# A change to a kernel

A Trainium2 kernel in raw Bass for eight cores. Each change is traced through the code before it is run; then its result is given, and at the end why.

## The inputs

From the reference program:

~~~python
kernel_name = 'mk_seq_postln_d1_jaxref_1024_518ee9'
def setup_inputs(seed: int = 0):
    np.random.seed(seed)
    _w = jnp.asarray
    def _L0_attn_setup():
        import jax, jax.numpy as jnp
        import numpy as np
        GAMMA = 0.9
        SCALE_BASE = 512.0
        def _xpos(x, downscale=False):
            B, L, D = x.shape
            half = D // 2
            scale_vec = (jnp.arange(0, D, 2, dtype=jnp.float32) + 0.4 * D) / (1.4 * D)
            power = jnp.arange(L, dtype=jnp.float32) / SCALE_BASE
            scale = scale_vec[None, :] ** power[:, None]
            if downscale:
                scale = 1.0 / scale
            inv_freq = 1.0 / 10000.0 ** (jnp.arange(half, dtype=jnp.float32) / half)
            sinusoid = jnp.arange(L, dtype=jnp.float32)[:, None] * inv_freq[None, :]
            sin = jnp.repeat(jnp.sin(sinusoid) * scale, 2, axis=-1)
            cos = jnp.repeat(jnp.cos(sinusoid) * scale, 2, axis=-1)
            x_even = x[..., 0::2]
            x_odd = x[..., 1::2]
            rot = jnp.stack((-x_odd, x_even), axis=-1).reshape(x.shape)
            return x * cos + rot * sin
        def _get_D(seq_len):
            n = jnp.arange(seq_len, dtype=jnp.float32)[:, None]
            m = jnp.arange(seq_len, dtype=jnp.float32)[None, :]
            D = GAMMA ** jnp.abs(n - m)
            return D
        key = jax.random.key(seed)
        k1, k2, k3, k4 = jax.random.split(key, 4)
        B, L, H, Dh = (8, 2048, 1024, 1024)
        X = jax.random.normal(k1, (B, L, H), dtype=jnp.float32)
        W_Q = jax.random.normal(k2, (H, Dh), dtype=jnp.float32) / H
        W_K = jax.random.normal(k3, (H, Dh), dtype=jnp.float32) / H
        W_V = jax.random.normal(k4, (H, Dh), dtype=jnp.float32) / H
        return {'X': X, 'W_Q': W_Q, 'W_K': W_K, 'W_V': W_V}
    _L0_attn_in = _L0_attn_setup()
    def _L0_ffn_setup():
        import jax, jax.numpy as jnp
        import numpy as np
        D_MODEL = 1024
        D_FF = 4096
        NUM_EXPERTS = 8
        TOP_K = 2
        BATCH = 4
        SEQ = 2048
        key = jax.random.key(seed)
        ks = jax.random.split(key, 8)
        s = 0.02
        x = jax.random.normal(ks[0], (BATCH, SEQ, D_MODEL), dtype=jnp.float32)
        router_w = jax.random.normal(ks[1], (D_MODEL, NUM_EXPERTS), dtype=jnp.float32) * s
        router_b = jnp.zeros((NUM_EXPERTS,), dtype=jnp.float32)
        W1 = jax.random.normal(ks[2], (NUM_EXPERTS, D_MODEL, D_FF), dtype=jnp.float32) * s
        b1 = jnp.zeros((NUM_EXPERTS, D_FF), dtype=jnp.float32)
        W2 = jax.random.normal(ks[3], (NUM_EXPERTS, D_FF, D_MODEL), dtype=jnp.float32) * s
        b2 = jnp.zeros((NUM_EXPERTS, D_MODEL), dtype=jnp.float32)
        return {'x': x, 'router_w': router_w, 'router_b': router_b, 'W1': W1, 'b1': b1, 'W2': W2, 'b2': b2}
    _L0_ffn_in = _L0_ffn_setup()
    _d = {
        "L0_attn_X": _L0_attn_in["X"],
        "L0_attn_W_Q": _L0_attn_in["W_Q"],
        "L0_attn_W_K": _L0_attn_in["W_K"],
        "L0_attn_W_V": _L0_attn_in["W_V"],
        "L0_ffn_router_w": _L0_ffn_in["router_w"],
        "L0_ffn_router_b": _L0_ffn_in["router_b"],
        "L0_ffn_W1": _L0_ffn_in["W1"],
        "L0_ffn_b1": _L0_ffn_in["b1"],
        "L0_ffn_W2": _L0_ffn_in["W2"],
        "L0_ffn_b2": _L0_ffn_in["b2"],
    }
    _x0 = _d["L0_attn_X"]
    _d["L0_attn_X"] = jax.random.normal(jax.random.fold_in(jax.random.key(seed), 1), (8, 4096, 1024), dtype=_x0.dtype)
    del _x0
    return _d
~~~

## The kernel

This version passes the check below. Parts that the changes do not touch are left out, as marked.

~~~python
import contextlib
import itertools
import numpy as np
import ml_dtypes
import concourse.bass as bass
import concourse.mybir as mybir
from concourse.bass_utils import run_bass_kernel_spmd
F32 = mybir.dt.float32
BF16 = mybir.dt.bfloat16
I32 = mybir.dt.int32
U32 = mybir.dt.uint32
AF = mybir.ActivationFunctionType
ALU = mybir.AluOpType
AX = mybir.AxisListType.X
L = 4096
D = 1024
DC = 8
TC = 32
NQ = 32
DFF = 4096
FC = 32
NE = 8
BAND = 384
GW = 2 * BAND + 128
TT = 256
NTILE = 2 * L // TT + NE - 1
SEG = L
NSLOT = NE * SEG + TT
FAR = 1048576.0
K_IOTA, K_THR, K_TILE, K_BASE, K_COL, K_TOK, K_ONE = 0, 8, 23, 62, 70, 72, 104
K_ALL = 112
GAMMA = 0.9
EPS = 1e-5
# ... lines 34 to 51 left out
    part = np.arange(128, dtype=np.float32)[:, None]
# ... lines 53 to 61 left out
def win_chunks(t):
    return max(0, t - BAND // 128), min(TC, t + 1 + BAND // 128)
class Steps:
    def __init__(self):
        self.n = 0
    def up(self):
        self.n += 1
        return self.n
def build():
    nc = bass.Bass("TRN2", target_bir_lowering=False)
    xt = nc.dram_tensor("xt", [D, L], F32, kind="ExternalInput").ap()
    xtok = nc.dram_tensor("xtok", [L, D], F32, kind="ExternalInput").ap()
    wq_d = nc.dram_tensor("wq", [128, DC * D], F32, kind="ExternalInput").ap()
    wk_d = nc.dram_tensor("wk", [4 * 128, 2048], F32, kind="ExternalInput").ap()
    wv_d = nc.dram_tensor("wv", [2 * 128, 4096], F32, kind="ExternalInput").ap()
    cq_d = nc.dram_tensor("cq", [512, L], F32, kind="ExternalInput").ap()
    sq_d = nc.dram_tensor("sq", [512, L], F32, kind="ExternalInput").ap()
    ck_d = nc.dram_tensor("ck", [512, L], F32, kind="ExternalInput").ap()
    sk_d = nc.dram_tensor("sk", [512, L], F32, kind="ExternalInput").ap()
    g_d = nc.dram_tensor("gband", [128, GW], F32, kind="ExternalInput").ap()
    sm_d = nc.dram_tensor("small", [128, 384], BF16, kind="ExternalInput").ap()
    k_d = nc.dram_tensor("consts", [128, K_ALL], F32, kind="ExternalInput").ap()
    empty_d = nc.dram_tensor("empty", [NSLOT, 4], I32, kind="ExternalInput").ap()
    rw_d = nc.dram_tensor("rw", [D, NE], F32, kind="ExternalInput").ap()
    rbb_d = nc.dram_tensor("rbb", [128, NE], F32, kind="ExternalInput").ap()
    wa_d = [nc.dram_tensor(f"wa{j}", [NE * 128, 2048], F32, kind="ExternalInput").ap() for j in range(4)]
    wf_d = [None] + [nc.dram_tensor(f"wf{j}", [NE * 128, 8192], F32, kind="ExternalInput").ap() for j in range(1, 8)]
    b1_d = nc.dram_tensor("b1", [NE * 128, FC], F32, kind="ExternalInput").ap()
    b2_d = nc.dram_tensor("b2", [NE, D], F32, kind="ExternalInput").ap()
    out_d = nc.dram_tensor("out", [L, D], F32, kind="ExternalOutput").ap()
    x2k_d = nc.dram_tensor("x2k_s", [L, D], BF16, kind="Internal").ap()
    slot_d = nc.dram_tensor("slot_s", [NSLOT, 4], I32, kind="Internal").ap()
    SB_BASE = 18432
    SB_LIMIT = 229376 - 256
    class Bump:
        def __init__(self, base):
            self.off = base
        def sb(self, name, shape, dtype):
            self.off = (self.off + 31) & ~31
            t = nc.alloc_sbuf_tensor_at(name, shape, dtype, offset=self.off)
            self.off += int(np.prod(shape[1:])) * (2 if dtype == BF16 else 4)
            assert self.off <= SB_LIMIT, (name, self.off)
            return t
    P = Bump(SB_BASE)
# ... lines 106 to 139 left out
    wix_s = P.sb("wix_s", [128, NTILE], I32)
# ... lines 141 to 146 left out
    A = Bump(persist_end)
# ... lines 148 to 150 left out
    Z = Bump(kv_end)
# ... lines 152 to 159 left out
    Z = Bump(kv_end)
# ... lines 161 to 171 left out
    rsc_s = Z.sb("rsc_s", [128, 1024], F32)
    pb_s = Z.sb("pb_s", [128, GW], BF16)
    pt_s = Z.sb("pt_s", [128, 7 * 128], BF16)
    g_s = Z.sb("g_s", [128, GW], F32)
    xr_s = [Z.sb(f"xr{i}", [128, D], F32) for i in range(2)]
    Z = Bump(persist_end)
    w2_s = [Z.sb(f"w2g{g}", [128, 8192], BF16) for g in range(4)]
    w1_s = [Z.sb(f"w1g{g}", [128, 8192], BF16) for g in range(4)]
    assert Z.off == kv_end
    xg_s = [Z.sb(f"xg{i}", [128, 2 * D], BF16) for i in range(3)]
    ag_s = Z.sb("ag_s", [128, 2 * D], F32)
    h_s = Z.sb("h_s", [128, FC * TT], BF16)
    xT_s = [Z.sb(f"xT{i}", [128, DC * TT], BF16) for i in range(2)]
    b2_s = Z.sb("b2_s", [128, D], F32)
    yv_s = Z.sb("yv_s", [128, 2 * D], F32)
    on_s = Z.sb("on_s", [128, 2 * D], F32)
    psA = nc.alloc_psum_tensor("psA", [128, 1024], F32)
    psA2 = nc.alloc_psum_tensor("psA2", [128, 1024], F32)
    psB = nc.alloc_psum_tensor("psB", [128, 1024], F32)
    psT = nc.alloc_psum_tensor("psT", [128, 1024], BF16)
    psC = nc.alloc_psum_tensor("psC", [128, 512], F32)
    stack = contextlib.ExitStack()
    sem = lambda name: stack.enter_context(nc.semaphore(name))
    with stack:
# ... lines 196 to 246 left out
        slix0_done = sem("slix0_done")
        zero_done = sem("zero_done")
        sl_ld = [sem(f"sl_ld{i}") for i in range(5)]
        xg_ld = [sem(f"xg_ld{i}") for i in range(3)]
        b1_ld = [sem(f"b1_ld{i}") for i in range(2)]
        b2_ld = sem("b2_ld")
        wa_ld = [sem(f"wa_ld{k}") for k in range(4)]
        w1_ld = [sem(f"w1_ld{g}") for g in range(4)]
        w2_ld = [sem(f"w2_ld{g}") for g in range(4)]
        ag_ld = sem("ag_ld")
        xT_ps = sem("xT_ps")
        xT_cp = sem("xT_cp")
        h_ps = sem("h_ps")
        h_done = sem("h_done")
        y_ps = sem("y_ps")
        w2_half = sem("w2_half")
        ab_done = sem("ab_done")
        yv_done = sem("yv_done")
# ... lines 265 to 269 left out
        def kv_order(tb):
            idx = range(4 * tb, 4 * tb + 4)
            if tb in (0, 7):
                return [("k", i) for i in idx] + [("v", i) for i in idx]
            return [(kind, i) for i in idx for kind in ("k", "v")]
        def sp_kv(e):
            for idx in range(32):
# ... lines 277 to 280 left out
                if idx == 0:
                    e.wait_ge(xsl_ld[0], 16)
                e.dma_start(out=cs_s[sl][:, 0:512], in_=ck_d[row, col]).then_inc(cs_ld[sl], 16)
                e.dma_start(out=cs_s[sl][:, 512:1024], in_=sk_d[row, col]).then_inc(cs_ld[sl], 16)
                if idx == 8:
                    e.dma_start(out=sm_s[:], in_=sm_d).then_inc(pre_ld, 16)
# ... lines 287 to 289 left out
        def sp_turns(e, t):
            sl = t % 2
            tok = slice(t * 128, (t + 1) * 128)
            if t >= 2:
                e.wait_ge(q_rot, 2 * (t - 1))
            e.dma_start(out=cqs_s[sl][:].rearrange("p (c n) -> p c n", n=128),
                        in_=cq_d.rearrange("(c p) n -> p c n", p=128)[:, :, tok]).then_inc(cqs_ld[sl], 16)
            e.dma_start(out=sqs_s[sl][:].rearrange("p (c n) -> p c n", n=128),
                        in_=sq_d.rearrange("(c p) n -> p c n", p=128)[:, :, tok]).then_inc(cqs_ld[sl], 16)
        def sp_rows(e, t):
            if t >= 2:
                e.wait_ge(v1_add, t - 1)
            e.dma_start(out=xr_s[t % 2][:], in_=xtok[t * 128:(t + 1) * 128, :]).then_inc(xr_ld[t % 2], 16)
# ... lines 303 to 323 left out
        def _(e):
            sp_kv(e)
            sp_attention(e)
            e.wait_ge(out_wr, 32 * NTILE)
        def pool_slab(e, tb):
            if tb >= 2:
                e.wait_ge(v_ps, 4 * (tb - 1))
                e.wait_ge(k_ps, 8 * (tb - 1))
            e.dma_start(out=xsl_s[tb % 2][:].rearrange("p (c n) -> p c n", n=512),
                        in_=xt.rearrange("(c p) n -> p c n", p=128)[:, :, tb * 512:(tb + 1) * 512]
                        ).then_inc(xsl_ld[tb % 2], 16)
        def pool_kv(e):
            pool_slab(e, 0)
            for i in range(4):
                e.dma_start(out=wk_s[i][:], in_=wk_d[i * 128:(i + 1) * 128, :]).then_inc(wk_ld[i], 16)
            for i in range(2):
                e.dma_start(out=wv_s[i][:], in_=wv_d[i * 128:(i + 1) * 128, :]).then_inc(wv_ld[i], 16)
            pool_slab(e, 1)
            e.dma_start(out=rwb_s[:].rearrange("p (c e) -> p c e", e=NE),
                        in_=rw_d.rearrange("(c p) e -> p c e", p=128)).then_inc(rw_ld, 16)
            for tb in range(2, 8):
                pool_slab(e, tb)
        bound = {}
        def pool_tile_load(e, t):
            if t >= 2:
                e.wait_ge(q_ps, t - 1)
            e.dma_start(out=xq_s[t % 2][:].rearrange("p (c n) -> p c n", n=128),
                        in_=xt.rearrange("(c p) n -> p c n", p=128)[:, :, t * 128:(t + 1) * 128]
                        ).then_inc(xq_ld[t % 2], 16)
        def pool_scatter(e, u):
            sl = u % 4
            e.wait_ge(si_done, u + 1)
            e.wait_ge(pay_done, u + 1)
            if u == 0:
                e.wait_ge(empty_wr, 16)
            for k in range(2):
                e.indirect_dma_start(slot_d, bass.IndirectOffsetOnAxis(si_s[sl][:, k:k + 1], 0),
                                     pay_s[sl][:, 4 * k:4 * k + 4], None).then_inc(slot_wr[sl], 16)
        def pool_attention(e):
# ... lines 363 to 368 left out
            for t in range(NQ + 3):
# ... lines 370 to 373 left out
                for g in range(3):
                    k = t - (8 * g + 12)
                    if 0 <= k < 4:
                        e.wait_ge(pv_ps, 8 * g + 11)
                        part = slice(k * 2048, (k + 1) * 2048)
                        if g == 0:
                            e.dma_start(out=w1_s[0][:, part], in_=wa_d[k][0:128, :]).then_inc(wa_ld[k], 16)
                        else:
                            e.dma_start(out=w1_s[g][:, part], in_=wf_d[g][0:128, part]).then_inc(w1_ld[g], 16)
                if t == NQ - 1:
                    e.wait_ge(q_ps, NQ)
                    for i in range(3):
                        z = e.memset(xg_s[i][:], 0.0)
                    z.then_inc(zero_done, 1)
                    e.wait_ge(s_ps, 4 * NQ)
                    for g in range(2):
                        e.dma_start(out=w2_s[g][:], in_=wf_d[4 + g][0:128, :]).then_inc(w2_ld[g], 16)
        def pool_slots(e, i):
            if i >= 5:
                e.wait_ge(out_wr, 32 * (i - 4))
            for h in range(2):
                at = slix0_s[:, h:h + 1] if i == 0 else slix_s[:, 2 * i + h:2 * i + h + 1]
                e.indirect_dma_start(sl_s[i % 5][:, 4 * h:4 * h + 4], None, slot_d,
                                     bass.IndirectOffsetOnAxis(at, 0)
                                     ).then_inc(sl_ld[i % 5], 16)
        def pool_tokens(e, i):
            e.wait_ge(sl_ld[i % 5], 32 * (i // 5 + 1))
            if i >= 3:
                e.wait_ge(xT_ps, 2 * (i - 2))
                e.wait_ge(ag_fill, 2 * (i - 2))
            for h in range(2):
                e.indirect_dma_start(xg_s[i % 3][:, h * D:(h + 1) * D], None, x2k_d,
                                     bass.IndirectOffsetOnAxis(sl_s[i % 5][:, 4 * h:4 * h + 1], 0),
                                     bounds_check=bound["token"], oob_is_err=False).then_inc(xg_ld[i % 3], 16)
        def pool_first_bias(e, i):
            if i >= 2:
                e.wait_ge(h_done, FC * (i - 1))
            e.indirect_dma_start(b1_s[i % 2][:], None, b1_d, bass.IndirectOffsetOnAxis(bix_s[:, i:i + 1], 0),
                                 bounds_check=bound["weight"], oob_is_err=False).then_inc(b1_ld[i % 2], 16)
        def pool_second_bias(e, i):
            if i >= 1:
                e.wait_ge(ab_done, 2 * i)
            e.indirect_dma_start(b2_s[:], None, b2_d, bass.IndirectOffsetOnAxis(eix_s[:, i:i + 1], 0),
                                 bounds_check=bound["expert"], oob_is_err=False).then_inc(b2_ld, 16)
        def pool_w1_quarter(e, i, k):
            e.wait_ge(h_ps, 16 * (i - 1) + k + 1)
            e.indirect_dma_start(w1_s[0][:, k * 2048:(k + 1) * 2048], None, wa_d[k],
                                 bass.IndirectOffsetOnAxis(wix_s[:, i:i + 1], 0),
                                 bounds_check=bound["weight"], oob_is_err=False).then_inc(wa_ld[k], 16)
        def pool_w1(e, i, g):
            e.wait_ge(h_ps, 16 * (i - 1) + 4 * g + 4)
            e.indirect_dma_start(w1_s[g][:], None, wf_d[g], bass.IndirectOffsetOnAxis(wix_s[:, i:i + 1], 0),
                                 bounds_check=bound["weight"], oob_is_err=False).then_inc(w1_ld[g], 16)
        def pool_w2(e, i, g):
            if g % 2 == 0:
                e.wait_ge(w2_half, 2 * (i - 1) + g // 2 + 1)
            else:
                e.wait_ge(y_ps, 4 * (i - 1) + g + 1)
            e.indirect_dma_start(w2_s[g][:], None, wf_d[4 + g], bass.IndirectOffsetOnAxis(wix_s[:, i:i + 1], 0),
                                 bounds_check=bound["weight"], oob_is_err=False).then_inc(w2_ld[g], 16)
        def pool_rows_out(e, i, h):
            e.wait_ge(out_done, 2 * i + h + 1)
            e.indirect_dma_start(out_d, bass.IndirectOffsetOnAxis(sl_s[i % 5][:, 4 * h:4 * h + 1], 0),
                                 on_s[:, h * D:(h + 1) * D], None,
                                 bounds_check=bound["token"], oob_is_err=False).then_inc(out_wr, 16)
        def pool_sums_in(e, i):
            if i >= 1:
                e.wait_ge(out_wr, 32 * i)
            for h in range(2):
                e.wait_ge(ag_fill, 2 * i + h + 1)
                e.indirect_dma_start(ag_s[:, h * D:(h + 1) * D], None, out_d,
                                     bass.IndirectOffsetOnAxis(sl_s[i % 5][:, 4 * h + 2:4 * h + 3], 0),
                                     bounds_check=bound["token"], oob_is_err=False).then_inc(ag_ld, 16)
        def pool_experts(e):
            e.wait_ge(slix0_done, 2)
# ... lines 449 to 452 left out
            e.wait_ge(zero_done, 1)
            bound["token"] = e.to_reg(L - 1)
            bound["weight"] = e.to_reg(NE * 128 - 1)
            bound["expert"] = e.to_reg(NE - 1)
            pool_slots(e, 0)
            pool_tokens(e, 0)
            e.wait_ge(slix_done, 2)
            pool_slots(e, 1)
            e.wait_ge(map_done, 3)
            pool_first_bias(e, 0)
            pool_tokens(e, 1)
            pool_slots(e, 2)
            e.wait_ge(pv_ps, NQ)
            e.dma_start(out=w1_s[3][:], in_=wf_d[3][0:128, :]).then_inc(w1_ld[3], 16)
            for g in range(2, 4):
                e.dma_start(out=w2_s[g][:], in_=wf_d[4 + g][0:128, :]).then_inc(w2_ld[g], 16)
            for i in range(NTILE):
                more = i + 1 < NTILE
                if i >= 1:
                    pool_w2(e, i, 3)
                if i + 2 < NTILE:
                    pool_tokens(e, i + 2)
                if more:
                    pool_first_bias(e, i + 1)
                    for k in range(4):
                        pool_w1_quarter(e, i + 1, k)
                if i >= 1:
                    pool_rows_out(e, i - 1, 0)
                    pool_rows_out(e, i - 1, 1)
                if more:
                    pool_w1(e, i + 1, 1)
                pool_second_bias(e, i)
                pool_sums_in(e, i)
                if more:
                    pool_w1(e, i + 1, 2)
                    pool_w1(e, i + 1, 3)
                if i + 3 < NTILE:
                    pool_slots(e, i + 3)
                if more:
                    for g in range(3):
                        pool_w2(e, i + 1, g)
            pool_rows_out(e, NTILE - 1, 0)
            pool_rows_out(e, NTILE - 1, 1)
        @block.gpsimd
        def _(e):
            pool_kv(e)
            pool_attention(e)
            pool_experts(e)
# ... lines 501 to 529 left out
        def pe_kv(e):
            for tb in range(8):
                e.wait_ge(xsl_ld[tb % 2], 16 * (tb // 2 + 1))
                for kind, idx in kv_order(tb):
                    if kind == "k":
                        pe_key(e, idx)
                    else:
                        pe_value(e, idx)
# ... lines 538 to 553 left out
        def pe_probs_transpose(e, t):
            lo, hi = win_chunks(t)
            e.wait_ge(pb_done, t + 1)
            if t == 0:
                e.wait_ge(pre_ld, 48)
            if t >= 2:
                e.wait_ge(x2t_cp, t - 1 if t < NQ - 1 else NQ - 1)
            for i in range(hi - lo):
                tr = e.transpose(psT[:, i * 128:(i + 1) * 128], pb_s[:, i * 128:(i + 1) * 128], id_s)
            tr.then_inc(pt_ps, 1)
        def pe_pv(e, t):
            lo, hi = win_chunks(t)
            e.wait_ge(q_free, min(t + 3, NQ))
            e.wait_ge(pt_cp, t + 1)
            for i in range(hi - lo):
                for nb in range(2):
                    mm = e.matmul(psB[:, nb * 512:(nb + 1) * 512], pt_s[:, i * 128:(i + 1) * 128],
                                  v_s[lo + i][:, nb * 512:(nb + 1) * 512],
                                  start=(i == 0), stop=(i == hi - lo - 1))
            mm.then_inc(pv_ps, 1)
# ... lines 574 to 590 left out
        def pe_x2_transpose(e, t):
            e.wait_ge(x2k_done, t + 1)
            e.wait_ge(pt_cp, min(t + 2, NQ) if t != NQ - 2 else NQ - 1)
            for c in range(DC):
                tr = e.transpose(psT[:, c * 128:(c + 1) * 128], x2k_t[t % 2][:, c * 128:(c + 1) * 128], id_s)
            tr.then_inc(x2_ps, 1)
        def pe_rank(e, u):
            e.wait_ge(oh_done, u + 1)
            e.wait_ge(lg_up, u + 1)
            if u >= 1:
                e.wait_ge(base_up, u)
            e.matmul(psC[:, 8:16], below_s, ohb_s[u % 4][:], start=True, stop=True)
            e.matmul(psC[:, 16:24], every_s, ohb_s[u % 4][:], start=True, stop=True).then_inc(rank_ps, 1)
        def pe_router(e, u):
            e.wait_ge(x2t_cp, u + 1)
            if u == 0:
                e.wait_ge(rw_ld, 16)
            if u >= 1:
                e.wait_ge(base_up, u)
            for di in range(DC):
                mm = e.matmul(psC[:, 0:NE], x2t_t[u % 2][:, di * 128:(di + 1) * 128],
                              rwb_s[:, di * NE:(di + 1) * NE], start=(di == 0), stop=(di == DC - 1))
            mm.then_inc(r_ps, 1)
# ... lines 614 to 641 left out
        def pe_tokens(e, i, h):
            e.wait_ge(xg_ld[i % 3], 32 * (i // 3 + 1))
            e.wait_ge(x2t_cp, NQ)
            if 2 * i + h >= 1:
                e.wait_ge(xT_cp, 2 * i + h)
            for c in range(DC):
                tr = e.transpose(psT[:, c * 128:(c + 1) * 128],
                                 xg_s[i % 3][:, h * D + c * 128:h * D + (c + 1) * 128], id_s)
            tr.then_inc(xT_ps, 1)
        def pe_first(e, i, g):
            if g >= 1:
                e.wait_ge(w1_ld[g], 16 * (i + 1) + (48 if g < 3 else 0))
            for k in range(4):
                if g == 0:
                    e.wait_ge(wa_ld[k], 16 * (i + 1))
                n = 16 * i + 4 * g + k
                ps = psA if n % 4 < 2 else psA2
                if n >= 4:
                    e.wait_ge(h_done, 2 * (n - 3))
                for b in range(2):
                    for di in range(DC):
                        mm = e.matmul(ps[:, (n % 2) * 512 + b * TT:(n % 2) * 512 + (b + 1) * TT],
                                      w1_s[g][:, k * 2048 + di * 256 + b * 128:k * 2048 + di * 256 + (b + 1) * 128],
                                      xT_s[i % 2][:, di * TT:(di + 1) * TT],
                                      start=(di == 0), stop=(di == DC - 1))
                mm.then_inc(h_ps, 1)
        def pe_second(e, i, nb, kh, h):
            c, g = 4 * i + 2 * nb + h, 2 * nb + kh
            if kh == 0 and c >= 2:
                e.wait_ge(yv_done, c - 1)
            if h == 0:
                e.wait_ge(w2_ld[g], 16 * (i + 1))
            for fc in range(16 * kh, 16 * kh + 16):
                if nb == 0 and h == 0:
                    e.wait_ge(h_done, FC * i + fc + 1)
                mm = e.matmul(psB[:, h * 512:(h + 1) * 512],
                              h_s[:, fc * TT + h * 128:fc * TT + (h + 1) * 128],
                              w2_s[g][:, (fc % 16) * 512:(fc % 16 + 1) * 512],
                              start=(fc == 0), stop=(fc == FC - 1))
            if kh == 1:
                mm.then_inc(y_ps, 1)
            elif h == 1:
                mm.then_inc(w2_half, 1)
        def pe_experts(e):
            e.wait_ge(exp_done, 4 * NQ)
# ... lines 687 to 700 left out
        def _(e):
            pe_kv(e)
            pe_attention(e)
            pe_experts(e)
        v = Steps()
        def dve_value(e, idx):
            ps = psA2 if idx % 2 == 0 else psB
            e.wait_ge(v_ps, idx + 1)
            e.tensor_copy(v_s[idx][:], ps[:]).then_inc(v_cp, 1)
        def dve_key(e, idx):
# ... lines 711 to 722 left out
            e.wait_ge(dve, v.up())
            e.tensor_sub(kt_s[pr][:, col], t1, t2).then_inc(k_rot, 1)
            e.wait_ge(k_rot, 2 * idx + 1)
            e.tensor_mul(t1, ko, Ct).then_inc(dve, 1)
            v.up()
            e.tensor_mul(t2, ke, St).then_inc(dve, 1)
            e.wait_ge(dve, v.up())
            e.tensor_add(kt_s[pr + 4][:, col], t1, t2).then_inc(k_rot, 1)
        def dve_kv(e):
            for tb in range(8):
                order = kv_order(tb)
                if tb in (0, 7):
                    order = [order[i] for i in (0, 1, 2, 4, 3, 5, 6, 7)]
                else:
                    order = [order[i ^ 1] for i in range(8)]
                for kind, idx in order:
                    if kind == "k":
                        dve_key(e, idx)
                    else:
                        dve_value(e, idx)
# ... lines 743 to 782 left out
        def dve_ln1(e, t):
            e.wait_ge(pv_ps, t + 1)
            e.wait_ge(xr_ld[t % 2], 16 * (t // 2 + 1))
            if t >= 1:
                e.wait_ge(x2k_done, t)
            e.tensor_add(v1_s[:], psB[:], xr_s[t % 2][:]).then_inc(v1_add, 1)
            e.wait_ge(v1_add, t + 1)
            dve_norm(e, v1_s[:], t, -0.5)
        def dve_max(e, t, q):
            ps = psA if q % 2 == 0 else psA2
            e.wait_ge(s_ps, 4 * t + q + 1)
            if t >= 1 and q == 0:
                e.wait_ge(eq_done, t)
            e.reduce_max(mq_s[:, q:q + 1], ps[:], axis=AX, negate=True).then_inc(m_done, 1)
        def dve_least(e, t):
            a, b, mn = s1_s[:, 0:1], s1_s[:, 1:2], s1_s[:, 2:3]
            e.wait_ge(m_done, 4 * t + 4)
            e.tensor_tensor(a, mq_s[:, 0:1], mq_s[:, 1:2], ALU.min).then_inc(dve, 1)
            v.up()
            e.tensor_tensor(b, mq_s[:, 2:3], mq_s[:, 3:4], ALU.min).then_inc(dve, 1)
            e.wait_ge(dve, v.up())
            e.tensor_tensor(mn, a, b, ALU.min).then_inc(dve, 1)
            e.wait_ge(dve, v.up())
            e.tensor_scalar(dq_s[:], mq_s[:], -1.0, mn, op0=ALU.mult, op1=ALU.add).then_inc(dq_done, 1)
        def dve_probs(e, t):
# ... lines 808 to 810 left out
            e.wait_ge(dve, v.up())
            e.reduce_sum(zz, t4, axis=AX).then_inc(dve, 1)
            e.wait_ge(dve, v.up())
            e.reciprocal(rz, zz).then_inc(dve, 1)
# ... lines 815 to 830 left out
        def dve_choose(e, u):
# ... lines 832 to 837 left out
            if u == 0:
                e.wait_ge(pre_ld, 48)
            e.tensor_add(lg_s[:], psC[:, 0:NE], rbb_s[:]).then_inc(lg_up, 1)
            e.wait_ge(lg_up, u + 1)
            e.max(mx_s[:], lg_s[:]).then_inc(dve, 1)
# ... lines 843 to 879 left out
        def dve_place(e, u):
# ... lines 881 to 893 left out
            e.wait_ge(dve, v.n)
            e.reduce_sum(rk_s[:], pr_s[:].rearrange("p (k x) -> p k x", x=8), axis=AX).then_inc(dve, 1)
            e.wait_ge(dve, v.up())
            if u >= 4:
                e.wait_ge(slot_wr[sl], 32 * (u // 4))
            e.tensor_copy(si_s[sl][:], rk_s[:]).then_inc(si_done, 1)
        def dve_map(e):
# ... lines 901 to 907 left out
            e.wait_ge(dve, v.up())
            e.reduce_sum(n_s[:], gt_s[:, 0:120].rearrange("p (x k) -> p x k", k=15), axis=AX).then_inc(dve, 1)
            e.wait_ge(dve, v.up())
            e.tensor_scalar(nt_s[:], n_s[:], 1.0, None, op0=ALU.add).then_inc(dve, 1)
# ... lines 912 to 918 left out
            e.wait_ge(dve, v.up())
            e.reduce_sum(ei_s[:], over, axis=AX).then_inc(dve, 1)
            e.wait_ge(dve, v.up())
            e.tensor_tensor(over, over, nt_s[:].unsqueeze(1).broadcast_to([128, NTILE, 8]), ALU.mult).then_inc(dve, 1)
            e.wait_ge(dve, v.up())
            e.reduce_sum(st_s[:], over, axis=AX).then_inc(dve, 1)
            e.wait_ge(dve, v.up())
            e.tensor_sub(st_s[:], tile, st_s[:]).then_inc(dve, 1)
# ... lines 927 to 930 left out
            e.wait_ge(dve, v.up())
            e.tensor_scalar(row_s[:], row_s[:], float(NE * SEG), None, op0=ALU.min).then_inc(dve, 1)
            v.up()
            e.tensor_scalar(ei_s[:], ei_s[:], float(NE - 1), None, op0=ALU.min).then_inc(dve, 1)
            e.wait_ge(dve, v.up())
            for h in range(2):
# ... lines 937 to 941 left out
            e.tensor_copy(bix_s[:], row_s[:]).then_inc(map_done, 1)
            e.tensor_copy(wix_s[:, 0:1], row_s[:, 0:1]).then_inc(dve, 1)
            v.up()
            e.tensor_copy(eix_s[:, 0:1], ei_s[:, 0:1]).then_inc(dve, 1)
# ... lines 946 to 950 left out
            e.tensor_add(eix_s[:, 1:NTILE], st_s[:, 1:NTILE], ei_s[:, 1:NTILE]).then_inc(map_done, 1)
            e.tensor_add(wix_s[:, 1:NTILE], st_s[:, 1:NTILE], row_s[:, 1:NTILE]).then_inc(map_done, 1)
        def dve_attention(e):
            e.wait_ge(pre_ld, 48)
# ... lines 955 to 984 left out
        def dve_tokens(e, i, h):
            e.wait_ge(xT_ps, 2 * i + h + 1)
            if i >= 2:
                e.wait_ge(h_ps, 16 * (i - 1))
            e.tensor_copy(xT_s[i % 2][:].rearrange("p (c n) -> p c n", n=TT)[:, :, h * 128:(h + 1) * 128],
                          psT[:].rearrange("p (c n) -> p c n", n=128)).then_inc(xT_cp, 1)
        def dve_fill(e, i):
            e.wait_ge(xg_ld[i % 3], 32 * (i // 3 + 1))
            if i == 0:
                e.wait_ge(zero_done, 1)
                e.wait_ge(pt_ps, NQ)
            else:
                e.wait_ge(sum_done, 2 * i)
            for h in range(2):
                e.tensor_copy(ag_s[:, h * D:(h + 1) * D], xg_s[i % 3][:, h * D:(h + 1) * D]).then_inc(ag_fill, 1)
        def dve_weigh(e, i, j):
            nb, h = j // 2, j % 2
            e.wait_ge(y_ps, 4 * i + j + 1)
            if j == 0 and i >= 1:
                e.wait_ge(out_done, 2 * i)
            gate = sl_s[i % 5][:, 4 * h + 1:4 * h + 2].bitcast(F32)
            cols = slice(h * D + nb * 512, h * D + (nb + 1) * 512)
            e.tensor_scalar(yv_s[:, cols], psB[:, h * 512:(h + 1) * 512], gate, None,
                            op0=ALU.mult).then_inc(yv_done, 1)
        def dve_sum(e, i, h):
            if h == 0:
                e.wait_ge(ag_ld, 32 * (i + 1))
                e.wait_ge(b2_ld, 16 * (i + 1))
            gate = sl_s[i % 5][:, 4 * h + 1:4 * h + 2].bitcast(F32)
            a, y = ag_s[:, h * D:(h + 1) * D], yv_s[:, h * D:(h + 1) * D]
            e.scalar_tensor_tensor(a, b2_s[:], gate, a, op0=ALU.mult, op1=ALU.add).then_inc(ab_done, 1)
            e.wait_ge(ab_done, 2 * i + h + 1)
            e.wait_ge(yv_done, 4 * i + h + 3)
            e.tensor_add(y, y, a).then_inc(sum_done, 1)
        def dve_tile_norm(e, i, h):
            e.wait_ge(sum_done, 2 * i + h + 1)
            dve_norm(e, yv_s[:, h * D:(h + 1) * D], NQ + 2 * i + h, sl_s[i % 5][:, 4 * h + 3:4 * h + 4].bitcast(F32))
# ... lines 1022 to 1038 left out
        def _(e):
            dve_kv(e)
            dve_attention(e)
            dve_experts(e)
        a_ = Steps()
        def act_kv(e):
            for idx in range(32):
                if idx >= 2:
                    e.wait_ge(k_rot, 2 * (idx - 1))
                for half in range(2):
                    e.wait_ge(k_ps, 2 * idx + half + 1)
                    cols = slice(half * 512, (half + 1) * 512)
                    e.copy(kf_s[idx % 2][:, cols], psA[:, cols]).then_inc(kf_cp, 1)
        def act_norm(e, vbuf, dst, done, i, half):
            e.wait_ge(vep_done, i + 1)
            e.activation(s1_s[:, 10:11], s1_s[:, 13:14], AF.Ln).then_inc(act, 1)
            e.wait_ge(act, a_.up())
            if i >= 1:
                e.wait_ge(nmr_done, i)
            e.activation(s1_s[:, 11:12], s1_s[:, 10:11], AF.Exp, scale=half).then_inc(rstd_done, 1)
            e.wait_ge(rstd_done, i + 1)
            e.wait_ge(nmr_done, i + 1)
            e.activation(dst, vbuf, AF.Identity, bias=s1_s[:, 12:13], scale=s1_s[:, 11:12]).then_inc(done, 1)
        def act_exp(e, t, q):
            ps = psA if q % 2 == 0 else psA2
            e.wait_ge(m_done, 4 * t + q + 1)
            if t >= 1 and q == 0:
                e.wait_ge(pb_done, t)
            e.activation(exp_s[:, q * 1024:(q + 1) * 1024], ps[:], AF.Exp, bias=mq_s[:, q:q + 1],
                         accum_out=zq_s[:, q:q + 1]).then_inc(exp_done, 1)
        def act_choose(e, u):
            e.wait_ge(nd_done, u + 1)
            e.activation(ga_s[:, 1:2], ga_s[:, 0:1], AF.Exp).then_inc(e2_done, 1)
        def act_rest(e, t):
            e.wait_ge(dq_done, t + 1)
            e.wait_ge(exp_done, 4 * t + 4)
            e.activation(eq_s[:], dq_s[:], AF.Exp).then_inc(eq_done, 1)
        def act_probs_copy(e, u):
            lo, hi = win_chunks(u)
            e.wait_ge(pt_ps, u + 1)
            if u >= 1:
                e.wait_ge(pv_ps, u)
            e.copy(pt_s[:, 0:(hi - lo) * 128], psT[:, 0:(hi - lo) * 128]).then_inc(pt_cp, 1)
        def act_x2t_copy(e, u):
            e.wait_ge(x2_ps, u + 1)
            if u >= 2:
                e.wait_ge(r_ps, u - 1)
            e.copy(x2t_t[u % 2][:], psT[:]).then_inc(x2t_cp, 1)
        def act_ln1(e, u):
            e.wait_ge(v1_add, u + 1)
            if u >= 2:
                e.wait_ge(x2k_wr[u % 2], 16 * (u // 2))
                e.wait_ge(x2_ps, u - 1)
            act_norm(e, v1_s[:], x2k_t[u % 2][:], x2k_done, u, -0.5)
# ... lines 1093 to 1117 left out
        def act_tile_norm(e, i, h):
            if h == 0 and i >= 1:
                e.wait_ge(out_wr, 32 * i)
            act_norm(e, yv_s[:, h * D:(h + 1) * D], on_s[:, h * D:(h + 1) * D], out_done, NQ + 2 * i + h,
                     sl_s[i % 5][:, 4 * h + 3:4 * h + 4].bitcast(F32))
        def act_experts(e):
            for i in range(NTILE):
                e.wait_ge(b1_ld[i % 2], 16 * (i // 2 + 1))
                if i >= 1:
                    e.wait_ge(y_ps, 4 * i)
                for fc in range(FC):
                    n, b = 16 * i + fc // 2, fc % 2
                    ps = psA if n % 4 < 2 else psA2
                    e.wait_ge(h_ps, n + 1)
                    e.activation(h_s[:, fc * TT:(fc + 1) * TT],
                                 ps[:, (n % 2) * 512 + b * TT:(n % 2) * 512 + (b + 1) * TT], AF.Relu,
# ... lines 1134 to 1139 left out
        def _(e):
            act_kv(e)
            act_attention(e)
            act_experts(e)
    return nc
def kernel(L0_attn_X, L0_attn_W_Q, L0_attn_W_K, L0_attn_W_V,
# ... lines 1146 to 1148 left out
    f32 = np.float32
    wq_p = np.ascontiguousarray(
        np.asarray(L0_attn_W_Q, f32)[:, perm].reshape(DC, 128, D).transpose(1, 0, 2)).reshape(128, DC * D)
    wk_p = np.ascontiguousarray(
        np.asarray(L0_attn_W_K, f32)[:, perm].reshape(DC, 128, 2, 4, 128).transpose(3, 1, 0, 2, 4)).reshape(512, 2048)
    wv = np.ascontiguousarray(
        np.asarray(L0_attn_W_V, f32).reshape(DC, 128, 2, 512).transpose(2, 1, 0, 3)).reshape(256, 4096)
    rbb = np.ascontiguousarray(np.broadcast_to(
        np.asarray(L0_ffn_router_b, f32)[None, :], (128, NE)))
    w1 = np.asarray(L0_ffn_W1, f32).reshape(NE, DC, 128, 4, 4, 256).transpose(3, 0, 2, 4, 1, 5).reshape(
        4, NE, 128, 4, 2048)
    w2 = np.asarray(L0_ffn_W2, f32).reshape(NE, 2, 16, 128, 2, 512).transpose(4, 1, 0, 3, 2, 5).reshape(
        4, NE, 128, 16, 512)
    wf = [np.ascontiguousarray(w[j]).reshape(NE * 128, 8192) for w in (w1, w2) for j in range(4)]
    wa = [np.ascontiguousarray(w1[0, :, :, j]).reshape(NE * 128, 2048) for j in range(4)]
    b1 = np.ascontiguousarray(
        np.asarray(L0_ffn_b1, f32).reshape(NE, FC, 128).transpose(0, 2, 1)).reshape(NE * 128, FC)
    b2 = np.ascontiguousarray(np.asarray(L0_ffn_b2, f32))
    rw = np.ascontiguousarray(np.asarray(L0_ffn_router_w, f32))
    X = np.asarray(L0_attn_X, f32)
    nc = build()
    in_maps = []
    for b in range(8):
        xb = np.ascontiguousarray(X[b])
        in_maps.append({
            "xt": np.ascontiguousarray(xb.T), "xtok": xb,
            "wq": wq_p, "wk": wk_p, "wv": wv,
            "cq": cq, "sq": sq, "ck": ck, "sk": sk, "gband": g,
            "small": small, "consts": consts, "empty": empty, "rw": rw, "rbb": rbb,
            "b1": b1, "b2": b2, **{f"wf{j}": wf[j] for j in range(1, 8)}, **{f"wa{j}": wa[j] for j in range(4)},
        })
    res = run_bass_kernel_spmd(nc, in_maps, core_ids=list(range(8)))
    return np.stack([res.results[b]["out"] for b in range(8)], axis=0)
~~~

## The check

Each version is built for the chip and then run in the instruction-level simulator with its race detector on. The run must end, and the outputs must be finite and agree with the reference within bounds. A version can fail by a data race, a semaphore race, a deadlock, NaN or inf, wrong values, a read of memory that it has not written, or a refusal by the build. The simulator fills memory that was never written with NaN and refuses most reads of bytes that still belong to an earlier tile.

## Change 1, to the kernel above

~~~diff
--- before.py
+++ after.py
@@ -84,8 +84,12 @@
     empty_d = nc.dram_tensor("empty", [NSLOT, 4], I32, kind="ExternalInput").ap()
     rw_d = nc.dram_tensor("rw", [D, NE], F32, kind="ExternalInput").ap()
     rbb_d = nc.dram_tensor("rbb", [128, NE], F32, kind="ExternalInput").ap()
-    wa_d = [nc.dram_tensor(f"wa{j}", [NE * 128, 2048], F32, kind="ExternalInput").ap() for j in range(4)]
-    wf_d = [None] + [nc.dram_tensor(f"wf{j}", [NE * 128, 8192], F32, kind="ExternalInput").ap() for j in range(1, 8)]
+    wa_d = [nc.dram_tensor(f"wa{j}", [NE * 128, 8192], F32, kind="ExternalInput").ap() for j in range(1)]
+    wb1_d = nc.dram_tensor("wb1", [NE * 128, 8192], F32, kind="ExternalInput").ap()
+    wcd_d = nc.dram_tensor("wcd", [NE * 128, 16384], F32, kind="ExternalInput").ap()
+    w2ab_d = nc.dram_tensor("w2ab", [NE * 128, 16384], F32, kind="ExternalInput").ap()
+    w2c_d = nc.dram_tensor("w2c", [NE * 128, 8192], F32, kind="ExternalInput").ap()
+    w2d_d = nc.dram_tensor("w2d", [NE * 128, 8192], F32, kind="ExternalInput").ap()
     b1_d = nc.dram_tensor("b1", [NE * 128, FC], F32, kind="ExternalInput").ap()
     b2_d = nc.dram_tensor("b2", [NE, D], F32, kind="ExternalInput").ap()
     out_d = nc.dram_tensor("out", [L, D], F32, kind="ExternalOutput").ap()
@@ -175,8 +179,11 @@
     g_s = Z.sb("g_s", [128, GW], F32)
     xr_s = [Z.sb(f"xr{i}", [128, D], F32) for i in range(2)]
     Z = Bump(persist_end)
-    w2_s = [Z.sb(f"w2g{g}", [128, 8192], BF16) for g in range(4)]
-    w1_s = [Z.sb(f"w1g{g}", [128, 8192], BF16) for g in range(4)]
+    w2ab_s = Z.sb("w2ab_s", [128, 16384], BF16)
+    w2_s = [w2ab_s[:, 0:8192], w2ab_s[:, 8192:16384]] + [Z.sb(f"w2g{g}", [128, 8192], BF16)[:] for g in (2, 3)]
+    w1_s = [Z.sb(f"w1g{g}", [128, 8192], BF16)[:] for g in (0, 1)]
+    w1cd_s = Z.sb("w1cd_s", [128, 16384], BF16)
+    w1_s += [w1cd_s[:, 0:8192], w1cd_s[:, 8192:16384]]
     assert Z.off == kv_end
     xg_s = [Z.sb(f"xg{i}", [128, 2 * D], BF16) for i in range(3)]
     ag_s = Z.sb("ag_s", [128, 2 * D], F32)
@@ -250,9 +257,13 @@
         xg_ld = [sem(f"xg_ld{i}") for i in range(3)]
         b1_ld = [sem(f"b1_ld{i}") for i in range(2)]
         b2_ld = sem("b2_ld")
-        wa_ld = [sem(f"wa_ld{k}") for k in range(4)]
-        w1_ld = [sem(f"w1_ld{g}") for g in range(4)]
-        w2_ld = [sem(f"w2_ld{g}") for g in range(4)]
+        wa_ld = [sem(f"wa_ld{k}") for k in range(1)]
+        wb1_ld = sem("wb1_ld")
+        wcd_ld = sem("wcd_ld")
+        w1d_ld = sem("w1d_ld")
+        w2ab_ld = sem("w2ab_ld")
+        w2c_ld = sem("w2c_ld")
+        w2d_ld = sem("w2d_ld")
         ag_ld = sem("ag_ld")
         xT_ps = sem("xT_ps")
         xT_cp = sem("xT_cp")
@@ -377,17 +388,19 @@
                         e.wait_ge(pv_ps, 8 * g + 11)
                         part = slice(k * 2048, (k + 1) * 2048)
                         if g == 0:
-                            e.dma_start(out=w1_s[0][:, part], in_=wa_d[k][0:128, :]).then_inc(wa_ld[k], 16)
+                            col = slice(k % 4 * 2048, (k % 4 + 1) * 2048)
+                            e.dma_start(out=w1_s[0][:, part], in_=wa_d[k // 4][0:128, col]).then_inc(wa_ld[k // 4], 16)
+                        elif g == 1:
+                            e.dma_start(out=w1_s[1][:, part], in_=wb1_d[0:128, part]).then_inc(wb1_ld, 16)
                         else:
-                            e.dma_start(out=w1_s[g][:, part], in_=wf_d[g][0:128, part]).then_inc(w1_ld[g], 16)
+                            e.dma_start(out=w1_s[2][:, part], in_=wcd_d[0:128, part]).then_inc(wcd_ld, 16)
                 if t == NQ - 1:
                     e.wait_ge(q_ps, NQ)
                     for i in range(3):
                         z = e.memset(xg_s[i][:], 0.0)
                     z.then_inc(zero_done, 1)
                     e.wait_ge(s_ps, 4 * NQ)
-                    for g in range(2):
-                        e.dma_start(out=w2_s[g][:], in_=wf_d[4 + g][0:128, :]).then_inc(w2_ld[g], 16)
+                    e.dma_start(out=w2ab_s[:], in_=w2ab_d[0:128, :]).then_inc(w2ab_ld, 16)
         def pool_slots(e, i):
             if i >= 5:
                 e.wait_ge(out_wr, 32 * (i - 4))
@@ -415,22 +428,31 @@
                 e.wait_ge(ab_done, 2 * i)
             e.indirect_dma_start(b2_s[:], None, b2_d, bass.IndirectOffsetOnAxis(eix_s[:, i:i + 1], 0),
                                  bounds_check=bound["expert"], oob_is_err=False).then_inc(b2_ld, 16)
-        def pool_w1_quarter(e, i, k):
-            e.wait_ge(h_ps, 16 * (i - 1) + k + 1)
-            e.indirect_dma_start(w1_s[0][:, k * 2048:(k + 1) * 2048], None, wa_d[k],
+        def pool_w1a(e, i, k):
+            e.wait_ge(h_ps, 16 * (i - 1) + 4 * (k + 1))
+            e.indirect_dma_start(w1_s[0][:, k * 8192:(k + 1) * 8192], None, wa_d[k],
                                  bass.IndirectOffsetOnAxis(wix_s[:, i:i + 1], 0),
                                  bounds_check=bound["weight"], oob_is_err=False).then_inc(wa_ld[k], 16)
-        def pool_w1(e, i, g):
-            e.wait_ge(h_ps, 16 * (i - 1) + 4 * g + 4)
-            e.indirect_dma_start(w1_s[g][:], None, wf_d[g], bass.IndirectOffsetOnAxis(wix_s[:, i:i + 1], 0),
-                                 bounds_check=bound["weight"], oob_is_err=False).then_inc(w1_ld[g], 16)
-        def pool_w2(e, i, g):
-            if g % 2 == 0:
-                e.wait_ge(w2_half, 2 * (i - 1) + g // 2 + 1)
-            else:
-                e.wait_ge(y_ps, 4 * (i - 1) + g + 1)
-            e.indirect_dma_start(w2_s[g][:], None, wf_d[4 + g], bass.IndirectOffsetOnAxis(wix_s[:, i:i + 1], 0),
-                                 bounds_check=bound["weight"], oob_is_err=False).then_inc(w2_ld[g], 16)
+        def pool_w1b(e, i):
+            e.wait_ge(h_ps, 16 * (i - 1) + 8)
+            e.indirect_dma_start(w1_s[1], None, wb1_d, bass.IndirectOffsetOnAxis(wix_s[:, i:i + 1], 0),
+                                 bounds_check=bound["weight"], oob_is_err=False).then_inc(wb1_ld, 16)
+        def pool_w1cd(e, i):
+            e.wait_ge(h_ps, 16 * (i - 1) + 16)
+            e.indirect_dma_start(w1cd_s[:], None, wcd_d, bass.IndirectOffsetOnAxis(wix_s[:, i:i + 1], 0),
+                                 bounds_check=bound["weight"], oob_is_err=False).then_inc(wcd_ld, 16)
+        def pool_w2ab(e, i):
+            e.wait_ge(y_ps, 4 * (i - 1) + 2)
+            e.indirect_dma_start(w2ab_s[:], None, w2ab_d, bass.IndirectOffsetOnAxis(wix_s[:, i:i + 1], 0),
+                                 bounds_check=bound["weight"], oob_is_err=False).then_inc(w2ab_ld, 16)
+        def pool_w2c(e, i):
+            e.wait_ge(w2_half, i)
+            e.indirect_dma_start(w2_s[2], None, w2c_d, bass.IndirectOffsetOnAxis(wix_s[:, i:i + 1], 0),
+                                 bounds_check=bound["weight"], oob_is_err=False).then_inc(w2c_ld, 16)
+        def pool_w2d(e, i):
+            e.wait_ge(y_ps, 4 * i)
+            e.indirect_dma_start(w2_s[3], None, w2d_d, bass.IndirectOffsetOnAxis(wix_s[:, i:i + 1], 0),
+                                 bounds_check=bound["weight"], oob_is_err=False).then_inc(w2d_ld, 16)
         def pool_rows_out(e, i, h):
             e.wait_ge(out_done, 2 * i + h + 1)
             e.indirect_dma_start(out_d, bass.IndirectOffsetOnAxis(sl_s[i % 5][:, 4 * h:4 * h + 1], 0),
@@ -463,34 +485,33 @@
             pool_tokens(e, 1)
             pool_slots(e, 2)
             e.wait_ge(pv_ps, NQ)
-            e.dma_start(out=w1_s[3][:], in_=wf_d[3][0:128, :]).then_inc(w1_ld[3], 16)
-            for g in range(2, 4):
-                e.dma_start(out=w2_s[g][:], in_=wf_d[4 + g][0:128, :]).then_inc(w2_ld[g], 16)
+            e.dma_start(out=w1_s[3][:], in_=wcd_d[0:128, 8192:16384]).then_inc(w1d_ld, 16)
+            e.dma_start(out=w2_s[2], in_=w2c_d[0:128, :]).then_inc(w2c_ld, 16)
+            e.dma_start(out=w2_s[3], in_=w2d_d[0:128, :]).then_inc(w2d_ld, 16)
             for i in range(NTILE):
                 more = i + 1 < NTILE
                 if i >= 1:
-                    pool_w2(e, i, 3)
+                    pool_w2d(e, i)
                 if i + 2 < NTILE:
                     pool_tokens(e, i + 2)
                 if more:
                     pool_first_bias(e, i + 1)
-                    for k in range(4):
-                        pool_w1_quarter(e, i + 1, k)
+                    for k in range(1):
+                        pool_w1a(e, i + 1, k)
                 if i >= 1:
                     pool_rows_out(e, i - 1, 0)
                     pool_rows_out(e, i - 1, 1)
                 if more:
-                    pool_w1(e, i + 1, 1)
+                    pool_w1b(e, i + 1)
                 pool_second_bias(e, i)
                 pool_sums_in(e, i)
                 if more:
-                    pool_w1(e, i + 1, 2)
-                    pool_w1(e, i + 1, 3)
+                    pool_w1cd(e, i + 1)
                 if i + 3 < NTILE:
                     pool_slots(e, i + 3)
                 if more:
-                    for g in range(3):
-                        pool_w2(e, i + 1, g)
+                    pool_w2ab(e, i + 1)
+                    pool_w2c(e, i + 1)
             pool_rows_out(e, NTILE - 1, 0)
             pool_rows_out(e, NTILE - 1, 1)
         @block.gpsimd
@@ -649,11 +670,15 @@
                                  xg_s[i % 3][:, h * D + c * 128:h * D + (c + 1) * 128], id_s)
             tr.then_inc(xT_ps, 1)
         def pe_first(e, i, g):
-            if g >= 1:
-                e.wait_ge(w1_ld[g], 16 * (i + 1) + (48 if g < 3 else 0))
+            if g == 1:
+                e.wait_ge(wb1_ld, 64 + 16 * i)
+            if g == 2:
+                e.wait_ge(wcd_ld, 64 + 16 * i)
+            if g == 3 and i == 0:
+                e.wait_ge(w1d_ld, 16)
             for k in range(4):
-                if g == 0:
-                    e.wait_ge(wa_ld[k], 16 * (i + 1))
+                if g == 0 and k % 4 == 0:
+                    e.wait_ge(wa_ld[k // 4], 64 + 16 * i)
                 n = 16 * i + 4 * g + k
                 ps = psA if n % 4 < 2 else psA2
                 if n >= 4:
@@ -669,8 +694,8 @@
             c, g = 4 * i + 2 * nb + h, 2 * nb + kh
             if kh == 0 and c >= 2:
                 e.wait_ge(yv_done, c - 1)
-            if h == 0:
-                e.wait_ge(w2_ld[g], 16 * (i + 1))
+            if h == 0 and g != 1:
+                e.wait_ge((w2ab_ld, None, w2c_ld, w2d_ld)[g], 16 * (i + 1))
             for fc in range(16 * kh, 16 * kh + 16):
                 if nb == 0 and h == 0:
                     e.wait_ge(h_done, FC * i + fc + 1)
@@ -1160,7 +1185,9 @@
     w2 = np.asarray(L0_ffn_W2, f32).reshape(NE, 2, 16, 128, 2, 512).transpose(4, 1, 0, 3, 2, 5).reshape(
         4, NE, 128, 16, 512)
     wf = [np.ascontiguousarray(w[j]).reshape(NE * 128, 8192) for w in (w1, w2) for j in range(4)]
-    wa = [np.ascontiguousarray(w1[0, :, :, j]).reshape(NE * 128, 2048) for j in range(4)]
+    pairs = lambda a, j: np.concatenate([a[j], a[j + 1]], axis=1)
+    wa = [np.ascontiguousarray(wf[0][:, j * 8192:(j + 1) * 8192]) for j in range(1)]
+    wcd, w2ab = pairs(wf, 2), pairs(wf, 4)
     b1 = np.ascontiguousarray(
         np.asarray(L0_ffn_b1, f32).reshape(NE, FC, 128).transpose(0, 2, 1)).reshape(NE * 128, FC)
     b2 = np.ascontiguousarray(np.asarray(L0_ffn_b2, f32))
@@ -1175,7 +1202,8 @@
             "wq": wq_p, "wk": wk_p, "wv": wv,
             "cq": cq, "sq": sq, "ck": ck, "sk": sk, "gband": g,
             "small": small, "consts": consts, "empty": empty, "rw": rw, "rbb": rbb,
-            "b1": b1, "b2": b2, **{f"wf{j}": wf[j] for j in range(1, 8)}, **{f"wa{j}": wa[j] for j in range(4)},
+            "b1": b1, "b2": b2, **{f"wa{j}": wa[j] for j in range(1)},
+            "wb1": wf[1], "wcd": wcd, "w2ab": w2ab, "w2c": wf[6], "w2d": wf[7],
         })
     res = run_bass_kernel_spmd(nc, in_maps, core_ids=list(range(8)))
     return np.stack([res.results[b]["out"] for b in range(8)], axis=0)
~~~

### Trace

1. Hunks in diff order.
 - Inputs: `wa_d` becomes one [1024, 8192] tensor; `wf_d` becomes `wb1_d`, `wcd_d` and `w2ab_d` (both 16384 wide), `w2c_d`, `w2d_d`.
 - SBUF: `w2ab_s` and `w1cd_s` each join two groups; `w1_s` and `w2_s` become lists of access patterns.
 - Semaphores: `wa_ld` (one), `wb1_ld`, `wcd_ld`, `w1d_ld`, `w2ab_ld`, `w2c_ld`, `w2d_ld`.
 - `pool_attention`: first-tile loads under the new names.
 - New functions `pool_w1a`, `pool_w1b`, `pool_w1cd`, `pool_w2ab`, `pool_w2c`, `pool_w2d`.
 - `pool_experts`: direct loads under the new names; the tile loop calls the new functions.
 - `pe_first`, `pe_second`: new load waits.
 - Host: `pairs`, `wa`, `wcd`, `w2ab` and the input map.

2. Layout. The order is w2 groups 0 to 3, then w1 groups 0 to 3. `w2ab_s` takes 32768 bytes per partition in place of two buffers of 16384, and `w1cd_s` does the same. All sizes are multiples of 32, so every group keeps its address and `assert Z.off == kv_end` holds as before. The list elements are 2-D patterns, so `w1_s[g][:, k * 2048 + ...]` and `w2_s[g][:, (fc % 16) * 512:...]` slice the same columns.

3. Host data. `pairs(wf, 2)` joins `wf[2]` and `wf[3]` along columns: w1 groups 2 and 3. `pairs(wf, 4)` joins w2 groups 0 and 1. `wf[6]` and `wf[7]` feed `w2c` and `w2d`. `wa[0]` is all of `wf[0]`, whose columns are (quarter, di, 256), so columns k*2048 equal the old `wa[k]`. Row counts remain 1024, and `bound["weight"]` = 1023 fits every table. The casting loads are issued from GpSimd, the queue the Trainium skill's DMA page requires for a cast.

4. First-tile counts for w1. For g = 0, k = 0..3, `wa_ld[0]` gains 4 × 16 = 64; `pe_first` waits 64 + 16i. Tile 0 needs 64, tile 1 needs 80, tile 38 needs 672 = 64 + 38 × 16. Could a later load fill an earlier wait, as the DMA page warns for loads sharing a semaphore? `pool_w1a(1)` waits `h_ps` 4, and `h_ps` rises only after PE passed 64, so it cannot. `wb1_ld` and `wcd_ld` follow the same counts, with `h_ps` 8 and 16 ahead of the next load.

5. Group 3 of w1. Tile 0 reads the half loaded under `w1d_ld` 16. Later tiles have no wait of their own at g = 3, but `wcd_ld` 64 + 16i at g = 2 covers the single load that fills both halves, and PE is in order. Does tile i+1's load overwrite halves still being read? `pool_w1cd(e, i + 1)` waits `h_ps` 16i + 16, the last w1 matmul of tile i, so both halves are free. This place is sound.

6. `pool_w2ab(e, i)` waits `y_ps` 4(i-1) + 2. The first load at t = NQ-1 gives 16, and each later one 16, which agrees with the PE wait 16(i+1) at g = 0. Group 1 needs no wait, since the same load brings it and PE reaches group 0 first if nb and kh ascend; that loop is among the left-out lines of `pe_experts`. The old group 1 load used the same value, `4 * (i - 1) + 1 + 1`, meaning both halves of nb = 0 of tile i-1 are done, so groups 0 and 1 are free.

7. `pool_w2d(e, i)` waits `y_ps` 4i. The old expression for g = 3 was `4 * (i - 1) + 3 + 1` = 4i: unchanged. All outputs of tile i-1 are done, so group 3 is free.

8. `pool_w2c(e, i)` now waits `w2_half` i. The old value for g = 2 was `2 * (i - 1) + g // 2 + 1` = 2i. Has the rate of increments halved too? In `pe_second` the lines
 `if kh == 1: mm.then_inc(y_ps, 1)` and `elif h == 1: mm.then_inc(w2_half, 1)`
 are outside the diff. They fire for nb = 0 and nb = 1, so `w2_half` rises by 2 per tile: once after group 0 and once after group 2. The constant is now too small.
 - i = 1: the wait is met at 1, after group 0 of tile 0; reading of `w2_s[2]` by tile 0 finishes only at 2.
 - i = 2: met at 2, already reached at tile 0's group 2; tile 1's last read of group 2 gives 4.
 - i = 20: asks for 20, while the last read of group 2 in tile 19 gives 40.
 - i = 38: asks for 38 instead of 76.

9. Does another wait on the Pool queue close it? In the loop, `pool_w2ab(e, i + 1)` comes directly before, and its wait holds the queue until `y_ps` 4i + 2, the end of nb = 0 of tile i. The reads of `w2_s[2]` by tile i are in nb = 1, kh = 0, for h = 0 and h = 1: they come exactly after that point. Earlier waits in the trip are `out_wr` 32i, `ag_fill` 2i + 2, `h_ps` 16i + 16, `ab_done` 2i, and for later trips `out_wr` 32(i-2) in `pool_slots`. All concern work up to the end of w1 of tile i or output of tile i-1. None implies `y_ps` 4i + 3 or `w2_half` 2i + 2.

10. Follow tile 0. PE finishes group 1 for h = 1, so `y_ps` is 2. Pool issues the `w2ab_s` load, then finds `w2_half` at 1 or more and issues the indirect load into `w2_s[2]` with wix column 1. PE meanwhile waits `yv_done` 1 (c = 2) and then streams 16 matmuls from `w2_s[2]` for h = 0 and 16 for h = 1. The DMA write and these matmul reads cover the same 8192 columns on 128 partitions, with no edge from the reads to the write. The `w2c_ld` wait for tile 0 asks only 16, met by the first load, so PE is not held for the second. Both orders are possible, and the DMA rings do not wait for PE.

11. Other consequences. Tile i could multiply the next expert's weights where adjacent tiles belong to different experts, giving wrong values; the unordered accesses themselves come earlier and do not depend on the data. No wait exceeds the supply of its semaphore, so no hang is seen. The only uncertain item in the build is the 64 KiB source row of the double-width loads; the Trainium skill does not say it is illegal.

12. Forecast: the semaphore counts and layout of the merged loads hold, but `e.wait_ge(w2_half, i)` lets the reload of `w2_s[2]` run against the matmuls of the current tile. The race detector should report a write by DMA against PE reads from tile 0 on. Wrong values rank behind it.

Verdict before the run: it fails with a data race (chance of passing: 4 in 100).

### Result

The version failed with a data race.

~~~text
RaceCondition: Single-core race (core 0)
WRITE(w2g2_175) without proper synchronization with prior op READ(w2g2_175) which is PE instruction #6685, but this WRITE is only synchronized with PE instructions through #6684. The current op is SDMA packets on SWDGE queue 0 (qPoolDynamic) engines 0,1,2,3,4,5,6,7,8,9,10,11,12,13,14,15 (#151 on engine 0).
Prior Instruction I-9662 :  PE Matmult out=[dt.float32@psB_set:[[1024, 128], [1, 512]]] in=[dt.bfloat16@w2g2_175_set:[[8192, 128], [1, 512]], dt.bfloat16@h_s_184_set:[[8192, 128], [1, 128]]] start_tensor_calc=True stop_tensor_calc=False tile_size=(128, 128) tile_position=(0, 0) 
Current Instruction I-897 :  PL DMACopy out=[dt.bfloat16@w2g2_175_set:[[8192, 128], [1, 8192]]] in=[dt.float32@w2c_set:[[8192, 1024], [1, 8192]], dt.int32@wix_s_88_set+1:[[39, 128], [1, 1]], R[Pool_val_1023_846]] queue=qPoolDynamic mode=Copy oob_is_err=False cce_op=AluOpType.bypass single_packet=False ant_dge_precooked=False  update:S[w2c_ld]+=16
  F
~~~

## Trying a fix

Step 8 found this. PE #6685, with `start_tensor_calc=True`, is the first read of `w2g2_175`; I-897, the `w2c_ld` load, is ordered only through #6684, which fits the `y_ps` wait of step 9. The message is cut after "F". The wait needs both `w2_half` counts per tile.

~~~diff
--- before.py
+++ after.py
@@ -447,5 +447,5 @@
                                  bounds_check=bound["weight"], oob_is_err=False).then_inc(w2ab_ld, 16)
         def pool_w2c(e, i):
-            e.wait_ge(w2_half, i)
+            e.wait_ge(w2_half, 2 * i)
             e.indirect_dma_start(w2_s[2], None, w2c_d, bass.IndirectOffsetOnAxis(wix_s[:, i:i + 1], 0),
                                  bounds_check=bound["weight"], oob_is_err=False).then_inc(w2c_ld, 16)
~~~

Count 2i is raised by the last matmul on group 2 of tile i-1, so every read precedes the reload. The value equals the old one for g = 2, and Pool's order of waits is unchanged, so a new deadlock is unlikely. The double-width loads of tile 1 stand before I-897 in Pool order, which lowers the risk of a refusal. What remains is a hidden fault in later tiles or in the merged counts of `wcd_ld` and `w2ab_ld`. Chance of passing: 93 in 100.

The patched version passed the check.

The passing run confirms that `2 * i` closes the reported race and that the merged loads and their counts hold under this check; the patched version was not run on a chip. The patch cures the fault with the wait the buffer needs and gives up only the early reload of `w2_s[2]` that was the fault. The merged loads all remain, and no other printed wait needs mending.

## Why change 1 failed

A reload must be ordered after the last read of the buffer it overwrites. Where one semaphore's wait alone gives that order, its threshold must count every increment up to that read. The rule comes from the code's counts and the message. Before the change, `pool_w2` asked `w2_half` for 2i at g = 2, which held the reload of `w2_s[2]` until tile i-1 had read it for the last time. The change asked for i, and no other wait on the Pool queue covered the difference.

A chip could be harmed: SBUF has separate engine and DMA sides, and the Trainium skill's big-picture page calls unsynced concurrent access a real hazard.

The trace in hindsight. The forecast was right. Steps 8 and 9 decided it, and step 8's values hold when recounted.

Step 9 has a false number: `pool_slots(e, i + 3)` waits `out_wr` 32(i-1), not 32(i-2). Its list of the trip's earlier waits is also incomplete: among others it leaves out `y_ps` 4i in `pool_w2d`, `xT_ps` 2i and the `sl_ld` wait in `pool_tokens`, `h_done` 32i in `pool_first_bias` and `out_done` up to 2i in `pool_rows_out`. None of these waits orders tile i's group 2 reads, and the message shows the load ordered only through #6684, so the conclusion stands.

Step 6 rested on the left-out loop of `pe_experts`. The passing run of the patched version settles, for the build and the simulator, step 11's doubt about the wide source row. Step 11's possible wrong values share the cause, and the repair removes it.

To carry over. When a looped wait is split into one function per buffer, recount the increments per trip of each semaphore it names and check that the threshold, or another wait that also orders the reload, reaches the last read of the buffer being reloaded.
